# A change to a kernel

A Trainium2 kernel in raw Bass. Each change is traced through the code before it is run; then its result is given, and at the end why.

## The inputs

The reference program's inputs, by name, type and shape:

~~~text
L0_attn_x: float32 [2, 1024, 256]
L0_attn_W_in: float32 [1344, 256]
L0_attn_conv_w: float32 [768, 4]
L0_attn_dt_bias: float32 [64]
L0_attn_A_log: float32 [64]
L0_attn_D: float32 [64]
L0_attn_norm_w: float32 [512]
L0_attn_W_out: float32 [256, 512]
L0_ffn_w_gate: float32 [256, 8]
L0_ffn_w_gate_up: float32 [8, 256, 256]
L0_ffn_w_down: float32 [8, 128, 256]
L0_ffn_w_sh_gate_up: float32 [256, 1024]
L0_ffn_w_sh_down: float32 [512, 256]
L1_attn_w_qkv: float32 [768, 256]
L1_attn_b_qkv: float32 [768]
L1_attn_w_out: float32 [256, 256]
L1_attn_b_out: float32 [256]
L1_ffn_w1: float32 [1024, 256]
L1_ffn_b1: float32 [1024]
L1_ffn_w2: float32 [256, 1024]
L1_ffn_b2: float32 [256]
L2_attn_ln_scale: float32 [256]
L2_attn_ln_bias: float32 [256]
L2_attn_mix_k: float32 [256]
L2_attn_mix_v: float32 [256]
L2_attn_mix_r: float32 [256]
L2_attn_time_first: float32 [256]
L2_attn_time_decay: float32 [256]
L2_attn_Wk: float32 [256, 256]
L2_attn_Wv: float32 [256, 256]
L2_attn_Wr: float32 [256, 256]
L2_attn_Wo: float32 [256, 256]
L2_ffn_wq_gate: int32 [704, 256]
L2_ffn_s_gate: float32 [704]
L2_ffn_wq_up: int32 [704, 256]
L2_ffn_s_up: float32 [704]
L2_ffn_wq_down: int32 [256, 704]
L2_ffn_s_down: float32 [256]
L3_attn_ln1_g: float32 [256]
L3_attn_ln1_b: float32 [256]
L3_attn_ln2_g: float32 [256]
L3_attn_ln2_b: float32 [256]
L3_attn_tm_g: float32 [256]
L3_attn_tm_b: float32 [256]
L3_attn_time_decay: float32 [256]
L3_attn_time_first: float32 [256]
L3_attn_Wk: float32 [256, 256]
L3_attn_Wv: float32 [256, 256]
L3_attn_Wr: float32 [256, 256]
L3_attn_Wo: float32 [256, 256]
L3_attn_bo: float32 [256]
L3_attn_cm_g: float32 [256]
L3_attn_cm_b: float32 [256]
L3_attn_Wck: float32 [256, 1024]
L3_attn_Wcv: float32 [1024, 256]
L3_attn_Wcr: float32 [256, 256]
L3_ffn_router_weight: float32 [8, 256]
L3_ffn_router_bias: float32 [8]
L3_ffn_gate_up_proj: float32 [8, 256, 512]
L3_ffn_gate_up_proj_bias: float32 [8, 512]
L3_ffn_down_proj: float32 [8, 256, 256]
L3_ffn_down_proj_bias: float32 [8, 256]
~~~

## The kernel

This version passes the check below. Parts that the changes do not touch are left out, as marked.

~~~python
from contextlib import ExitStack
import concourse.bass as bass
from concourse import mybir
from concourse.alu_op_type import AluOpType as ALU
F32 = mybir.dt.float32
I32 = mybir.dt.int32
ACT = mybir.ActivationFunctionType
AX = mybir.AxisListType
P = 128
BATCH, SEQ, DIM = 2, 1024, 256
TOKENS = BATCH * SEQ
TILES = TOKENS // P
GROUP = 512
GT = GROUP // P
HALVES = SEQ // GROUP
DK = DIM // P
# ... lines 17 to 21 left out
SHARED = 4
# ... lines 23 to 32 left out
    at, found = 0, {}
# ... lines 34 to 40 left out
class Event:
    def __init__(self, sem, per, credit=0, base=0):
        self.sem, self.per, self.credit, self.base = sem, per, credit, base
    def grant(self, eng):
        eng.sem_inc(self.sem, self.credit)
    def done(self, trip, n=None):
        n = self.per - 1 if n is None else n
        return self.base + self.credit + trip * self.per + n + 1
    def room(self, trip, n=0):
        return self.base + trip * self.per + n + 1
# ... lines 51 to 54 left out
    def wait_room(self, pe, trip, n):
        pe.wait_ge(self.freed.sem, self.freed.room(trip, n))
    def wait_filled(self, eng, trip, n):
        eng.wait_ge(self.filled.sem, self.filled.done(trip, n))
# ... lines 59 to 63 left out
def layer0(nc, mem, ctx, io):
    sb, ps, sem = mem.scoped(ctx, "l0")
    RING = 4
    x, ident, ones = mem.x, mem.ident, mem.ones
    col, row = mem.col, mem.l0_row
    w = mem.l0
    before = sb("before", [P, 1, P])
    after = sb("after", [P, P])
    lower = mem.lower
    exp_a = sb("exp_a", [P, HEADS])
    stats = sb("stats", [P, TILES, 6])
    moments = sb("moments", [P, TILES, 2])
    rstd = sb("rstd", [P, TILES])
    xnT = sb("xnT", [P, DK, GROUP])
# ... lines 78 to 80 left out
    hT = sb("hT", [P, L0_UNITS, GROUP])
# ... lines 82 to 101 left out
    xn = r[:, 0:2, :, :].rearrange("p a h i -> p (a h i)").rearrange("p (t d) -> p t d", t=GT)
    sg = e[:, 0:2, :, :].rearrange("p a h i -> p a (h i)")
# ... lines 104 to 109 left out
    bank = [ps(f"l0_b{i}", [P, GROUP]) for i in range(8)]
# ... lines 111 to 123 left out
    moments_ready = Event(sem("l0_moments_ready"), 1)
    rstd_ready = Event(sem("l0_rstd_ready"), 1)
    xn_ready = Event(sem("l0_xn_ready"), 1)
# ... lines 127 to 132 left out
    silu_ready = Event(sem("l0_silu_ready"), L0_UNITS)
# ... lines 134 to 171 left out
    def _(pe):
        def mm(out, lhsT, rhs, start=True, stop=True, **kw):
            return nc.tensor.matmul(out, lhsT, rhs, start=start, stop=stop, **kw)
        def down(g, n):
# ... lines 176 to 194 left out
        with pe.Fori(0, BATCH) as b:
            with pe.Fori(0, HALVES) as half:
# ... lines 197 to 209 left out
                for t in range(GT):
                    for k in range(DK):
                        xt = xnT[:, k, t * P:(t + 1) * P]
                        mm(bank[7][:, 8 * t:8 * t + 8], xt, w.router[:, k, :], k == 0, k == DK - 1)
                    for k in range(DK):
                        xt = xnT[:, k, t * P:(t + 1) * P]
# ... lines 216 to 250 left out
                def b_and_cb(c):
                    tok = slice(c * P, (c + 1) * P)
# ... lines 253 to 264 left out
                for c in range(NCH):
                    tok = slice(c * P, (c + 1) * P)
# ... lines 267 to 382 left out
    def _(pool):
# ... lines 384 to 393 left out
        with pool.Fori(0, BATCH) as b:
            with pool.Fori(0, HALVES) as half:
                g = b * HALVES + half
                pool.wait_ge(a_ready.sem, a_ready.done(g))
                def out_scale(c):
                    pool.wait_ge(ssq_ready.sem, ssq_ready.done(g, c))
                    nc.gpsimd.tensor_tensor(yr[:, 1:2], yr[:, 0:1], mem.neg_half[:, 0:1], ALU.pow).then_inc(
# ... lines 401 to 415 left out
    def _(dve):
        def down_add(g, n):
# ... lines 418 to 420 left out
            for i, t in enumerate(tiles):
                xt = x[:, g * GT + t, :]
                scale = comb[:, t, u - SHARED:u - SHARED + 1] if u >= SHARED else 1.0
# ... lines 424 to 430 left out
        def out_add(g, c):
            dve.drain()
            dve.wait_ge(yr_ready.sem, yr_ready.done(g, c))
            xt = x[:, g * GT + c, :]
# ... lines 435 to 450 left out
        dve.wait_ge(mem.x_ready, 16 * (TILES // GT))
# ... lines 452 to 457 left out
        nc.vector.tensor_scalar(moments[:, :, 1], moments[:, :, 1], 1e-5, None, ALU.add).then_inc(
            moments_ready.sem, 1)
        dve.wait_ge(rstd_ready.sem, 1)
        with dve.Fori(0, BATCH) as b:
# ... lines 462 to 464 left out
            with dve.Fori(0, HALVES) as half:
# ... lines 466 to 470 left out
                last.then_inc(xn_ready.sem, 1)
# ... lines 472 to 519 left out
                for u in range(L0_UNITS):
# ... lines 521 to 523 left out
                    dve.wait_ge(silu_ready.sem, silu_ready.done(g, u))
                    nc.vector.tensor_tensor(hT[:, u, :], sg[:, u % 2, :], bank[5][:, :], ALU.mult).then_inc(
# ... lines 526 to 551 left out
                def finish_y(c):
                    tok = slice(c * P, (c + 1) * P)
# ... lines 554 to 560 left out
                    nc.vector.tensor_tensor(yg[:, :, :], yg[:, :, :], zs[:, :, tok], ALU.mult).then_inc(
# ... lines 562 to 603 left out
class Jobs:
# ... lines 605 to 619 left out
    def bank(self, job):
        return self.banks[:, self.place[job][0], :]
    def wait_room(self, pe, trip, job):
        b, n = self.place[job]
        pe.wait_ge(self.freed[b].sem, self.freed[b].room(trip, n))
    def fill(self, last, job):
        last.then_inc(self.filled[self.place[job][0]].sem, 1)
    def wait_filled(self, eng, trip, job):
        b, n = self.place[job]
        eng.wait_ge(self.filled[b].sem, self.filled[b].done(trip, n))
    def free(self, last, job):
        last.then_inc(self.freed[self.place[job][0]].sem, 1)
HB_TILES = SEQ // P
FFN_BLK = 8
BIT_EPS = 1e-8
def layer1(nc, mem, ctx, io):
    sb, ps, sem = mem.scoped(ctx, "l1")
    x, ident, ones, col, row, w = mem.x, mem.ident, mem.ones, mem.col, mem.row, mem.l1
    stats = sb("stats", [P, GT, 6])
    moments = sb("moments", [P, GT, 2])
    rstd = sb("rstd", [P, GT])
    xn = sb("xn", [P, GT, DIM])
    xnT = sb("xnT", [P, DK, GROUP])
# ... lines 643 to 645 left out
    hT = sb("hT", [P, FFN_BLK, GROUP])
# ... lines 647 to 658 left out
    at = 0
# ... lines 660 to 677 left out
    jobs = Jobs(mem, banks, BATCH, order)
    moments_ready = Event(sem("l1_moments_ready"), HALVES)
    rstd_ready = Event(sem("l1_rstd_ready"), HALVES)
    xn_ready = Event(sem("l1_xn_ready"), HALVES)
# ... lines 682 to 686 left out
    h_ready = Event(sem("l1_h_ready"), FFN_BLK * HALVES)
# ... lines 688 to 701 left out
    def _(pe):
        def mm(out, lhsT, rhs, start=True, stop=True):
            return nc.tensor.matmul(out, lhsT, rhs, start=start, stop=stop)
# ... lines 705 to 708 left out
        with pe.Fori(0, BATCH) as b:
            for hf in range(HALVES):
                pe.wait_ge(xn_ready.sem, xn_ready.done(b, hf))
# ... lines 712 to 714 left out
                        last = nc.tensor.transpose(jobs.bank(("xnT", hf, k))[:, t * P:(t + 1) * P],
                                                   xn[:, t, k * P:(k + 1) * P], ident[:, :])
# ... lines 717 to 740 left out
                pe.wait_ge(h_ready.sem, h_ready.done(b, (hf + 1) * FFN_BLK - 1))
# ... lines 742 to 790 left out
    def _(act):
        with act.Fori(0, BATCH) as b:
            for hf in range(HALVES):
                half = slice(hf * GROUP, (hf + 1) * GROUP)
                jobs.wait_filled(act, b, ("xnT", hf, 1))
                nc.scalar.activation(xnT[:, 1, :], jobs.bank(("xnT", hf, 1)), ACT.Copy).then_inc(xnT_act.sem, 1)
                jobs.free(act.drain(), ("xnT", hf, 1))
                for name, dst, base in (("k", kT, 2), ("q", qT, 0)):
                    for m in range(DK):
                        jobs.wait_filled(act, b, (name, hf, m))
                        nc.scalar.activation(dst[:, m, half], jobs.bank((name, hf, m)), ACT.Identity,
                                             bias=col("b_qkv", base + m)).then_inc(kq_ready.sem, 1)
                        jobs.free(act.drain(), (name, hf, m))
                for f in range(FFN_BLK):
                    jobs.wait_filled(act, b, ("f", hf, f))
                    nc.scalar.activation(hT[:, f, :], jobs.bank(("f", hf, f)), ACT.Gelu,
                                         bias=col("b1", f)).then_inc(h_ready.sem, 1)
                    jobs.free(act.drain(), ("f", hf, f))
            def turn(qt):
                jobs.wait_filled(act, b, ("t", qt, 1))
                if qt % GT == 0 and qt > 0:
                    jobs.wait_filled(act, b, ("c", qt // GT - 1, 1))
                at = (qt % GT) * P
                nc.scalar.activation(pT[:, GT:, at:at + P],
                                     jobs.bank(("t", qt, 1)).rearrange("p (t q) -> p t q", t=GT),
                                     ACT.Copy).then_inc(pT_act.sem, 1)
                jobs.free(act.drain(), ("t", qt, 1))
            def context(hf):
                for k in range(DK):
                    jobs.wait_filled(act, b, ("c", hf, k))
                    nc.scalar.activation(cT[:, k, :], jobs.bank(("c", hf, k)), ACT.Copy).then_inc(c_ready.sem, 1)
                    jobs.free(act.drain(), ("c", hf, k))
            for qt in range(HB_TILES):
# ... lines 824 to 831 left out
                for i in range(2):
                    jobs.free(act.drain(), ("s", qt, i))
# ... lines 834 to 840 left out
    def _(pool):
# ... lines 842 to 844 left out
        with pool.Fori(0, BATCH) as b:
            for hf in range(HALVES):
                pool.wait_ge(moments_ready.sem, moments_ready.done(b, hf))
                nc.gpsimd.tensor_tensor(rstd[:, :], moments[:, :, 1], mem.neg_half[:, 0:GT], ALU.pow).then_inc(
                    rstd_ready.sem, 1)
                pool.wait_ge(xn_ready.sem, xn_ready.done(b, hf))
                xg = x[:, bass.ds(b * HB_TILES + hf * GT, GT), :]
                nc.gpsimd.tensor_tensor(xg, xg, spread(bias_row[:, :], 1, GT), ALU.add).then_inc(bias_added.sem, 1)
    @block.vector
    def _(dve):
# ... lines 855 to 877 left out
        with dve.Fori(0, BATCH) as b:
            for hf in range(HALVES):
# ... lines 880 to 886 left out
                nc.vector.tensor_scalar(moments[:, :, 1], moments[:, :, 1], 1e-5, None, ALU.add).then_inc(
                    moments_ready.sem, 1)
                dve.wait_ge(rstd_ready.sem, rstd_ready.done(b, hf))
# ... lines 890 to 892 left out
                last.then_inc(xn_ready.sem, 1)
                jobs.wait_filled(dve, b, ("xnT", hf, 0))
                nc.vector.tensor_copy(xnT[:, 0, :], jobs.bank(("xnT", hf, 0))).then_inc(xnT_dve.sem, 1)
                jobs.free(dve.drain(), ("xnT", hf, 0))
                for t in range(GT // 2):
# ... lines 898 to 902 left out
                    jobs.free(dve.drain(), ("v", hf, t))
                dve.wait_ge(bias_added.sem, bias_added.done(b, hf))
                for t in range(GT // 2):
                    jobs.wait_filled(dve, b, ("d", hf, t))
                    xt = x[:, bass.ds(t0 + 2 * t, 2), :]
                    last = nc.vector.tensor_tensor(xt, xt, jobs.bank(("d", hf, t)).rearrange(
                        "p (t d) -> p t d", t=2), ALU.add)
                    jobs.free(last, ("d", hf, t))
            def turn(qt):
                jobs.wait_filled(dve, b, ("t", qt, 0))
                if qt % GT == 0 and qt > 0:
                    jobs.wait_filled(dve, b, ("c", qt // GT - 1, 1))
                at = (qt % GT) * P
                nc.vector.tensor_copy(pT[:, 0:GT, at:at + P],
                                      jobs.bank(("t", qt, 0)).rearrange("p (t q) -> p t q", t=GT)).then_inc(
                    pT_dve.sem, 1)
                jobs.free(dve.drain(), ("t", qt, 0))
            def project(hf):
# ... lines 921 to 923 left out
                for t in range(GT // 2):
                    jobs.wait_filled(dve, b, ("o", hf, t))
                    for i in range(2):
                        xt = x[:, b * HB_TILES + hf * GT + 2 * t + i, :]
                        last = nc.vector.scalar_tensor_tensor(
                            out=xt, in0=jobs.bank(("o", hf, t))[:, i * DIM:(i + 1) * DIM],
                            scalar=rsum[:, 2 * t + i:2 * t + i + 1], in1=xt, op0=ALU.mult, op1=ALU.add)
                    jobs.free(last, ("o", hf, t))
            for qt in range(HB_TILES):
# ... lines 933 to 939 left out
                if qt > 0:
                    turn(qt - 1)
                if qt % GT == 0 and qt > 0:
                    project(qt // GT - 1)
            turn(HB_TILES - 1)
            project(HALVES - 1)
            dve.drain()
QH = 704
Q_BLK = -(-QH // P)
ZERO_POINT = 128.0
P_START = 1.0 - 1e30
def q_rows(u):
    return min(P, QH - u * P)
# ... lines 953 to 961 stand in the diff
    keep = sb("keep", [P, 3, DK])
    part = sb("part", [P, DK, GROUP])
    x2 = part[:, :, :].rearrange("p a n -> p (a n)").rearrange("p (t d) -> p t d", t=GT)
# ... lines 965 to 976 left out
    e2v = xn[:, :, :].rearrange("p t d -> p (t d)").rearrange("p (a n) -> p a n", a=DK)
    rw = c2v
# ... lines 979 to 992 stand in the diff
    skip_added = Event(sem("l2_skip_added"), 1)
    mix_ready = Event(sem("l2_mix_ready"), 3)
# ... lines 995 to 1002 left out
    silu_ready = Event(sem("l2_silu_ready"), Q_BLK)
    h_ready = Event(sem("l2_h_ready"), Q_BLK, credit=2)
# ... lines 1005 to 1012 left out
    def _(pe):
        def mm(out, lhsT, rhs, start=True, stop=True):
            return nc.tensor.matmul(out, lhsT, rhs, start=start, stop=stop)
        def turn(g, name, src):
            for k in range(DK):
                jobs.wait_room(pe, g, (name, k))
                for t in range(GT):
                    last = nc.tensor.transpose(jobs.bank((name, k))[:, t * P:(t + 1) * P],
                                               src[:, t, k * P:(k + 1) * P], ident[:, :])
                jobs.fill(last, (name, k))
        pe.wait_ge(weights_ready, 1)
# ... lines 1024 to 1034 stand in the diff
                        for k in range(DK):
# ... lines 1036 to 1061 stand in the diff
        act.wait_ge(mem.col_ready, 16)
        nc.scalar.activation(wdec[:, :], mem.cols[:, COL_AT["time_decay"]:COL_AT["time_decay"] + DK],
                             ACT.Exp).then_inc(decay_exp, 1)
# ... lines 1065 to 1078 stand in the diff
                        nc.scalar.activation(dst[:, n, :], jobs.bank((name, n)), ACT.Copy).then_inc(kvr_ready.sem, 1)
                        jobs.free(act.drain(), (name, n))
                for n in range(DK):
                    jobs.wait_filled(act, g, ("r", n))
                    nc.scalar.activation(rr[:, n, :], jobs.bank(("r", n)), ACT.Sigmoid).then_inc(kvr_ready.sem, 1)
                    jobs.free(act.drain(), ("r", n))
# ... lines 1085 to 1109 stand in the diff
                    arg_pool.sem, 1)
                pool.wait_ge(q_ready.sem, q_ready.done(g))
                nc.gpsimd.tensor_tensor(e1[:, :, :], pmax[:, :, 0:GROUP], q[:, :, :], ALU.subtract).then_inc(
                    arg_pool.sem, 1)
                pool.wait_ge(exp_ready.sem, exp_ready.done(g, 2))
                nc.gpsimd.tensor_tensor(e2v[:, :, :], e2[:, :, :], vv[:, :, :], ALU.mult).then_inc(e2v_ready.sem, 1)
    @block.vector
# ... lines 1117 to 1122 stand in the diff
        for lo, hi, rows in ((0, Q_BLK - 1, P), (Q_BLK - 1, Q_BLK, q_rows(Q_BLK - 1))):
            d = w.down[0:rows, lo:hi, :]
            nc.vector.tensor_scalar(d, d.bitcast(I32), ZERO_POINT, None, ALU.subtract)
        dve.wait_ge(mem.row_ready, 16)
        dve.drain()
        for lo, hi, rows in ((0, Q_BLK - 1, P), (Q_BLK - 1, Q_BLK, q_rows(Q_BLK - 1))):
            d = w.down[0:rows, lo:hi, :]
            nc.vector.tensor_tensor(d, d, spread(row("s_down"), 1, hi - lo)[0:rows], ALU.mult)
        dve.drain().then_inc(weights_ready, 1)
# ... lines 1132 to 1137 stand in the diff
        with dve.Fori(0, BATCH) as b:
            nc.vector.memset(x2T[:, :, 0:1], 0.0)
            nc.vector.memset(pmax[:, :, 0:1], P_START)
            nc.vector.memset(num[:, :, 0:1], 0.0)
            nc.vector.memset(den[:, :, 0:1], 0.0)
# ... lines 1143 to 1167 stand in the diff
                jobs.free(dve.drain(), ("x2T", 0))
                dve.wait_ge(xT_act.sem, xT_act.done(g))
                for i, name in enumerate(("mix_k", "mix_v", "mix_r")):
                    for k in range(DK):
                        nc.vector.tensor_scalar(part[:, k, :], x2T[:, k, 0:GROUP], keep[:, i, k:k + 1], None, ALU.mult)
                    dve.drain()
                    for k in range(DK):
                        last = nc.vector.scalar_tensor_tensor(out=mixed[:, i, k, :], in0=x2T[:, k, 1:],
                                                              scalar=col(name, k), in1=part[:, k, :],
# ... lines 1177 to 1183 stand in the diff
                                                 initial=pmax[:, k, 0:1], op0=ALU.add, op1=ALU.max)
                dve.drain().then_inc(max_ready.sem, 1)
                for k in range(DK):
                    nc.vector.scalar_tensor_tensor(out=c1[:, k, :], in0=pmax[:, k, 0:GROUP], scalar=wdec[:, k:k + 1],
                                                   in1=pmax[:, k, 1:], op0=ALU.add, op1=ALU.subtract)
                dve.drain().then_inc(arg_dve.sem, 1)
                for k in range(DK):
                    nc.vector.scalar_tensor_tensor(out=q[:, k, :], in0=kk[:, k, :], scalar=col("time_first", k),
                                                   in1=pmax[:, k, 0:GROUP], op0=ALU.add, op1=ALU.max)
                dve.drain().then_inc(q_ready.sem, 1)
                for k in range(DK):
                    nc.vector.scalar_tensor_tensor(out=e2[:, k, :], in0=kk[:, k, :], scalar=col("time_first", k),
                                                   in1=q[:, k, :], op0=ALU.add, op1=ALU.subtract)
# ... lines 1197 to 1201 left out
                    nc.vector.tensor_tensor_scan(den[:, k, 1:], c1[:, k, :], c2[:, k, :], initial=den[:, k, 0:1],
                                                 op0=ALU.mult, op1=ALU.add)
                dve.drain()
# ... lines 1205 to 1211 stand in the diff
                nc.vector.tensor_tensor(c2v[:, :, :], e1[:, :, :], num[:, :, 0:GROUP], ALU.mult)
                nc.vector.tensor_tensor(c1[:, :, :], c1[:, :, :], e2[:, :, :], ALU.add)
                dve.drain()
                nc.vector.scalar_tensor_tensor(out=c2[:, :, :], in0=c1[:, :, :], scalar=0.0, in1=c1[:, :, :],
                                               op0=ALU.is_equal, op1=ALU.add)
# ... lines 1217 to 1222 stand in the diff
                dve.drain()
                nc.vector.tensor_tensor(c2v[:, :, :], c2v[:, :, :], c2[:, :, :], ALU.mult)
                for s in (pmax, num, den):
# ... lines 1226 to 1247 stand in the diff
I_BLK = 2
CM_BLK = 8
def layer3(nc, mem, ctx, io):
    sb, ps, sem = mem.scoped(ctx, "l3")
    x, ident, ones, col, row, w = mem.x, mem.ident, mem.ones, mem.col, mem.row, mem.l3
    stats = sb("stats", [P, GT, 6])
    moments = sb("moments", [P, GT, 2])
    rstd = sb("rstd", [P, GT])
    xn = sb("xn", [P, HB_TILES, DIM])
    tmp = sb("tmp", [P, GT, DIM])
    xnT = sb("xnT", [P, DK, SEQ])
# ... lines 1259 to 1267 left out
    hT = sb("hT", [P, 2, I_BLK, GROUP])
    x2 = sb("x2", [P, GT, DIM])
# ... lines 1270 to 1288 left out
    N_UNITS = HALVES * N_EXP
    PLAN = [("norm_x", 0), ("norm_l", 0), ("hidden", 0), ("norm_m", 0), ("activate", 0)]
    extra = {1: [("mix", 0), ("norm_x", 1)], 2: [("norm_l", 1)], 3: [("norm_m", 1)], 4: [("turn_l", 1)],
             5: [("mix", 1)], 6: [("time_row", 0)], 7: [("turn", 0)], 8: [("norm_c", 0)],
             9: [("turn_c", 0), ("bias", 0)], 10: [("kc", 0)], 11: [("vc", 0), ("turn", 1)], 12: [("norm_c", 1)],
# ... lines 1294 to 1325 left out
    jobs = Jobs(mem, banks, BATCH, [(n, i % 8) for i, n in enumerate(names)])
    norm_steps = [(step, n) for step, n in PLAN if step in ("norm_x", "norm_l", "norm_m", "turn", "norm_c")]
    norm_at = {step: i for i, step in enumerate(norm_steps)}
    NORMS = len(norm_steps)
    moments_ready = Event(sem("l3_moments_ready"), NORMS)
    rstd_ready = Event(sem("l3_rstd_ready"), NORMS)
    xn_ready = Event(sem("l3_xn_ready"), HALVES)
# ... lines 1333 to 1345 left out
    h_ready = Event(sem("l3_h_ready"), N_UNITS)
# ... lines 1347 to 1361 left out
    def _(pe):
        def mm(out, lhsT, rhs, start=True, stop=True):
            return nc.tensor.matmul(out, lhsT, rhs, start=start, stop=stop)
        def turn(b, name, hf, src, t0):
            for k in range(DK):
                jobs.wait_room(pe, b, (name, hf, k))
                for t in range(GT):
                    last = nc.tensor.transpose(jobs.bank((name, hf, k))[:, t * P:(t + 1) * P],
                                               src[:, t0 + t, k * P:(k + 1) * P], ident[:, :])
                jobs.fill(last, (name, hf, k))
        def norm_x(b, hf):
            pe.wait_ge(xn_ready.sem, xn_ready.done(b, hf))
# ... lines 1374 to 1398 left out
        def hidden(b, n):
            hf, e = n // N_EXP, n % N_EXP
            for m in range(I_BLK):
                for name, base in (("g", 0), ("u", I_BLK * P)):
                    jobs.wait_room(pe, b, (name, n, m))
                    c0 = base + m * P
                    for k in range(DK):
                        last = mm(jobs.bank((name, n, m)), w.gate_up[:, e * DK + k, c0:c0 + P],
                                  xnT[:, k, hf * GROUP:(hf + 1) * GROUP], k == 0, k == DK - 1)
                    jobs.fill(last, (name, n, m))
        def down(b, n):
            e = n % N_EXP
            pe.wait_ge(h_ready.sem, h_ready.done(b, n))
# ... lines 1412 to 1493 left out
    def _(act):
# ... lines 1495 to 1498 left out
        def norm_x(b, hf):
            half = slice(hf * GROUP, (hf + 1) * GROUP)
            jobs.wait_filled(act, b, ("xnT", hf, 1))
            nc.scalar.activation(xnT[:, 1, half], jobs.bank(("xnT", hf, 1)), ACT.Copy).then_inc(xnT_act.sem, 1)
            jobs.free(act.drain(), ("xnT", hf, 1))
# ... lines 1504 to 1506 left out
        def turn_l(b, hf):
# ... lines 1508 to 1512 left out
            nc.scalar.activation(xlT[:, 1, 1:], jobs.bank(("xl", hf, 1)), ACT.Identity, bias=col("tm_b", 1),
                                 scale=col("tm_g", 1)).then_inc(xlT_act.sem, 1)
            jobs.free(act.drain(), ("xl", hf, 1))
        def mix(b, hf):
            half = slice(hf * GROUP, (hf + 1) * GROUP)
            for n in range(DK):
                jobs.wait_filled(act, b, ("r", hf, n))
                nc.scalar.activation(rT[:, n, half], jobs.bank(("r", hf, n)), ACT.Sigmoid).then_inc(r_ready.sem, 1)
                jobs.free(act.drain(), ("r", hf, n))
        def hidden(b, n):
            for m in range(I_BLK):
                act.wait_ge(g_ready.sem, g_ready.done(b, n * I_BLK + m))
                nc.scalar.activation(s_[:, m, :], g_[:, m, :], ACT.Sigmoid, scale=ALPHA).then_inc(s_ready.sem, 1)
        def turn(b, hf):
            act.wait_ge(u_row_ready.sem, u_row_ready.done(b))
            if hf == 1:
                jobs.wait_filled(act, b, ("to", 0, GT // 2 - 1))
            for k in range(DK):
                last = nc.scalar.activation(toT[:, k, :], rT[:, k, hf * GROUP:(hf + 1) * GROUP], ACT.Copy,
                                            scale=ucol[:, k:k + 1])
            last.then_inc(to_ready.sem, 1)
        def turn_c(b, hf):
            jobs.wait_filled(act, b, ("xc", hf, 1))
            nc.scalar.activation(xcT[:, 1, 1:], jobs.bank(("xc", hf, 1)), ACT.Identity, bias=col("cm_b", 1),
                                 scale=col("cm_g", 1)).then_inc(xcT_act.sem, 1)
            jobs.free(act.drain(), ("xc", hf, 1))
        def channel_in(b, hf):
            for t in range(GT // 2):
# ... lines 1541 to 1543 left out
                jobs.free(act.drain(), ("rc", hf, t))
            for f in range(CM_BLK):
                jobs.wait_filled(act, b, ("kc", hf, f))
                nc.scalar.activation(kcT[:, f, :], jobs.bank(("kc", hf, f)), ACT.Relu).then_inc(relu_ready.sem, 1)
                jobs.free(act.drain(), ("kc", hf, f))
# ... lines 1549 to 1557 left out
    def _(pool):
        nc.gpsimd.iota(xnT[:, 0, :], pattern=[[-1, SEQ]], base=SEQ - 1, channel_multiplier=0,
                       allow_small_or_imprecise_dtypes=True).then_inc(steps_ready, 1)
        def power(b, n):
            pool.wait_ge(moments_ready.sem, moments_ready.done(b, n))
            nc.gpsimd.tensor_tensor(rstd[:, :], moments[:, :, 1], mem.neg_half[:, 0:GT], ALU.pow).then_inc(
                rstd_ready.sem, 1)
        def one_norm(step):
            return lambda b, hf: power(b, norm_at[step, hf])
        def hidden(b, n):
            for m in range(I_BLK):
                i = n * I_BLK + m
                pool.wait_ge(s_ready.sem, s_ready.done(b, i))
                nc.gpsimd.tensor_tensor(gs[:, m, :], g_[:, m, :], s_[:, m, :], ALU.mult).then_inc(gs_ready.sem, 1)
# ... lines 1572 to 1585 left out
    def _(dve):
        def normalise(b, n, src, dst, eps):
# ... lines 1588 to 1593 left out
            nc.vector.tensor_scalar(moments[:, :, 1], moments[:, :, 1], eps, None, ALU.add).then_inc(
                moments_ready.sem, 1)
            dve.wait_ge(rstd_ready.sem, rstd_ready.done(b, n))
# ... lines 1597 to 1606 left out
        def norm_x(b, hf):
            t0, half = hf * GT, slice(hf * GROUP, (hf + 1) * GROUP)
            normalise(b, norm_at["norm_x", hf], lambda t: x[:, b * HB_TILES + t0 + t, :], lambda t: xn[:, t0 + t, :],
                      1e-5).then_inc(xn_ready.sem, 1)
            jobs.wait_filled(dve, b, ("xnT", hf, 0))
            nc.vector.tensor_copy(xnT[:, 0, half], jobs.bank(("xnT", hf, 0))).then_inc(xnT_dve.sem, 1)
            jobs.free(dve.drain(), ("xnT", hf, 0))
# ... lines 1614 to 1622 left out
        def norm_m(b, hf):
# ... lines 1624 to 1629 left out
            nc.vector.tensor_tensor(lg[:, :, :], lg[:, :, :], spread(lmax[:, :], 2, N_EXP), ALU.subtract).then_inc(
# ... lines 1631 to 1638 left out
        def turn_l(b, hf):
# ... lines 1640 to 1643 left out
            jobs.free(dve.drain(), ("xl", hf, 0))
# ... lines 1645 to 1663 left out
        def mix(b, hf):
            half = slice(hf * GROUP, (hf + 1) * GROUP)
            dve.drain()
            for k in range(DK):
# ... lines 1668 to 1671 left out
                jobs.free(dve.drain(), ("v", hf, k))
        def hidden(b, n):
            e = n % N_EXP
            for m in range(I_BLK):
                jobs.wait_filled(dve, b, ("g", n, m))
                nc.vector.tensor_scalar(g_[:, m, :], jobs.bank(("g", n, m)), col("eb_gate", I_BLK * e + m), LIMIT,
                                        ALU.add, ALU.min).then_inc(g_ready.sem, 1)
                jobs.free(dve.drain(), ("g", n, m))
                jobs.wait_filled(dve, b, ("u", n, m))
                nc.vector.tensor_scalar(u_[:, m, :], jobs.bank(("u", n, m)), up_bias[:, I_BLK * e + m:I_BLK * e + m + 1],
                                        LIMIT + 1.0, ALU.add, ALU.min)
                jobs.free(dve.drain(), ("u", n, m))
        def activate(b, n):
# ... lines 1685 to 1688 left out
            last.then_inc(h_ready.sem, 1)
            dve.drain()
        def down(b, n):
            hf, e = n // N_EXP, n % N_EXP
            for t in range(GT // 2):
                jobs.wait_filled(dve, b, ("d", n, t))
                for i in range(2):
                    tile = hf * GT + 2 * t + i
                    xt = x[:, b * HB_TILES + tile, :]
# ... lines 1698 to 1702 left out
        def time_row(b, _):
# ... lines 1704 to 1708 left out
            jobs.free(dve.drain(), "time_row")
        def turn(b, hf):
            for t in range(GT // 2):
                jobs.wait_filled(dve, b, ("to", hf, t))
                t0 = hf * GT + 2 * t
                last = nc.vector.tensor_tensor(x2[:, 2 * t:2 * t + 2, :], xn[:, t0:t0 + 2, :],
                                               jobs.bank(("to", hf, t)).rearrange("p (t d) -> p t d", t=2), ALU.add)
                jobs.free(last, ("to", hf, t))
            dve.drain()
            normalise(b, norm_at["turn", hf], lambda t: x2[:, t, :], lambda t: tmp[:, t, :], L3_EPS)
            affine(tmp[:, :, :], "ln2_g", "ln2_b")
        def norm_c(b, hf):
            xg = x[:, bass.ds(b * HB_TILES + hf * GT, GT), :]
            nc.vector.tensor_tensor(xg, xg, x2[:, :, :], ALU.add)
            normalise(b, norm_at["norm_c", hf], lambda t: tmp[:, t, :], lambda t: tmp[:, t, :], L3_EPS).then_inc(xc_ready.sem, 1)
        def turn_c(b, hf):
# ... lines 1725 to 1727 left out
            jobs.free(dve.drain(), ("xc", hf, 0))
        def channel_out(b, hf):
            xg = x[:, bass.ds(b * HB_TILES + hf * GT, GT), :]
# ... lines 1731 to 1741 left out
        def bias(b, hf):
            jobs.wait_filled(dve, b, ("ct", hf))
            nc.vector.tensor_copy(combT[:, :], jobs.bank(("ct", hf))[0:N_EXP, :]).then_inc(combT_ready.sem, 1)
            jobs.free(dve.drain(), ("ct", hf))
            for t in range(GT // 2):
                jobs.wait_filled(dve, b, ("db", hf, t))
                xt = x[:, bass.ds(b * HB_TILES + hf * GT + 2 * t, 2), :]
# ... lines 1749 to 1775 left out
        self.region, self.at = region, 0
# ... lines 1777 to 1780 left out
class Memory(Named):
# ... lines 1782 to 1785 left out
        def sb(name, shape, dt=F32):
            return ctx.enter_context(nc.sbuf_tensor(f"{prefix}_{name}", shape, dt))
        def ps(name, shape, dt=F32):
            return ctx.enter_context(nc.psum_tensor(name, shape, dt))
        def sem(name):
            return self.ctx.enter_context(nc.semaphore(name))
        return sb, ps, sem
    def after_l0(self):
        sb, _, sem = self.scoped(self.ctx, "mid")
        self.rows = sb("vector_rows", [P, N_ROWS])
# ... lines 1796 to 1799 left out
        w.gate, w.up = [take(DK, QH) for _ in range(2)]
        w.down = take(Q_BLK, DIM)
        w.sem = sem("w_l2")
# ... lines 1803 to 1806 left out
        w.sem, w.loads = sem("w_l3"), 10
        take = Taker(self.region_a)
        w.gate_up = take(N_EXP * DK, 2 * I_BLK * P)
        w.down = take(N_EXP * I_BLK, DIM)
# ... lines 1811 to 1816 left out
    def load_l2(self, sp, io):
# ... lines 1818 to 1822 left out
        down = w.down.bitcast(I32)
# ... lines 1824 to 1838 left out
    def col(self, name, n=0):
        at = COL_AT[name] + n
        return self.cols[:, at:at + 1]
    def l0_row(self, name):
        at = L0_ROW_AT[name]
        return self.l0_rows[:, at:at + dict(L0_ROWS)[name]]
    def row(self, name):
        at = ROW_AT[name]
        return self.rows[:, at:at + dict(ROWS)[name]]
def start_up(nc, mem, ctx, io):
    sb, _, sem = mem.scoped(mem.ctx, "all")
    mem.x = sb("x", [P, TILES, DIM])
    mem.ident = sb("ident", [P, P])
    mem.ones = sb("ones", [P, P])
    mem.neg_half = sb("neg_half", [P, TILES])
    mem.lower = sb("lower", [P, N_EXP, N_EXP])
    mem.cols = sb("cols", [P, N_COLS])
    mem.l0_rows = sb("l0_rows", [P, N_L0_ROWS])
    mem.x_ready, mem.col_ready = sem("x_ready"), sem("col_ready")
    mem.l0_row_ready, mem.row_ready = sem("l0_row_ready"), sem("row_ready")
    mem.const_ready, mem.n_const = sem("const_ready"), 1
    mem.region_a = sb("region_a", [P, 13088])
    mem.region_b = sb("region_b", [P, 6144])
# ... lines 1862 to 1867 left out
    w.down = take(L0_UNITS, DIM)
# ... lines 1869 to 1875 left out
    l1.sem = sem("w_l1")
# ... lines 1877 to 1880 left out
        at = i * 512 + u * P
# ... lines 1882 to 1917 left out
    sem = mem.ctx.enter_context(nc.semaphore("out_written"))
# ... lines 1919 to 1927 left out
        mem = Memory(nc, whole)
# ... lines 1929 to 1938 left out
def lay_out(v):
# ... lines 1940 to 1944 left out
    def rows(*parts):
# ... lines 1946 to 1999 left out
~~~

## The check

Each version is built for the chip and then run in the instruction-level simulator with its race detector on. The run must end, and the outputs must be finite and agree with the reference within bounds. A version can fail by a data race, a semaphore race, a deadlock, NaN or inf, wrong values, a read of memory that it has not written, or a refusal by the build. The simulator fills memory that was never written with NaN and refuses most reads of bytes that still belong to an earlier tile.

## Change 1, to the kernel above

~~~diff
--- before.py
+++ after.py
@@ -953,9 +953,11 @@
 def layer2(nc, mem, ctx, io):
     sb, ps, sem = mem.scoped(ctx, "l2")
     x, ident, ones, col, row, w = mem.x, mem.ident, mem.ones, mem.col, mem.row, mem.l2
-    stats = sb("stats", [P, GT, 6])
-    moments = sb("moments", [P, 2, GT, 2])
-    rstd = sb("rstd", [P, 2, GT])
+    stats = sb("stats", [P, TILES, 6])
+    moments = sb("moments", [P, TILES, 2])
+    rstd = sb("rstd", [P, TILES])
+    moments2 = sb("moments2", [P, GT, 2])
+    rstd2 = sb("rstd2", [P, GT])
     xn = sb("xn", [P, GT, DIM])
     xnT = sb("xnT", [P, DK, GROUP])
     x2T = sb("x2T", [P, DK, 1 + GROUP])
@@ -979,14 +981,18 @@
     sg = sb("sg", [P, 2, GROUP])
     hT = sb("hT", [P, Q_BLK, GROUP])
     banks = ps("l2_banks", [P, 8, GROUP])
-    names = [("xnT", k) for k in range(DK)] + [("x2T", k) for k in range(DK)]
-    names += [(n, k) for n in ("k", "v", "r") for k in range(DK)]
-    for u in range(Q_BLK):
-        names += [("g", u), ("u", u)]
-    names += [("o", t) for t in range(GT // 2)]
+    ORDER = ["xnT", 0, 1, "x2T", 2, "k", "v", "r", 3, 4, 5, "down", "o"]
+    names = []
+    for part_ in ORDER:
+        if isinstance(part_, int):
+            names += [("g", part_), ("u", part_)]
+        else:
+            names += [(part_, k) for k in range(2)]
     jobs = Jobs(mem, banks, BATCH * HALVES, [(n, i % 8) for i, n in enumerate(names)])
-    moments_ready = Event(sem("l2_moments_ready"), 2)
-    rstd_ready = Event(sem("l2_rstd_ready"), 2)
+    moments_ready = Event(sem("l2_moments_ready"), 1)
+    rstd_ready = Event(sem("l2_rstd_ready"), 1)
+    moments2_ready = Event(sem("l2_moments2_ready"), 1)
+    rstd2_ready = Event(sem("l2_rstd2_ready"), 1)
     xn_ready = Event(sem("l2_xn_ready"), 2)
     xT_dve = Event(sem("l2_xT_dve"), 2)
     xT_act = Event(sem("l2_xT_act"), 2)
@@ -1024,11 +1030,15 @@
         with pe.Fori(0, BATCH) as b:
             with pe.Fori(0, HALVES) as half:
                 g = b * HALVES + half
-                pe.wait_ge(xn_ready.sem, xn_ready.done(g, 0))
-                turn(g, "xnT", xn)
-                pe.wait_ge(xn_ready.sem, xn_ready.done(g, 1))
-                turn(g, "x2T", x2)
-                for i, (name, m) in enumerate((("k", w.k), ("v", w.v), ("r", w.r))):
+                def hidden(u):
+                    rows = q_rows(u)
+                    for name, m in (("g", w.gate), ("u", w.up)):
+                        jobs.wait_room(pe, g, (name, u))
+                        for k in range(DK):
+                            last = mm(jobs.bank((name, u))[0:rows, :], m[:, k, u * P:u * P + rows], xnT[:, k, :],
+                                      k == 0, k == DK - 1)
+                        jobs.fill(last, (name, u))
+                def time_mix(i, name, m):
                     pe.wait_ge(mix_ready.sem, mix_ready.done(g, i))
                     for n in range(DK):
                         jobs.wait_room(pe, g, (name, n))
@@ -1036,26 +1046,38 @@
                             last = mm(jobs.bank((name, n)), m[:, k, n * P:(n + 1) * P], mixed[:, i, k, :],
                                       k == 0, k == DK - 1)
                         jobs.fill(last, (name, n))
-                for u in range(Q_BLK):
-                    rows = q_rows(u)
-                    for name, m in (("g", w.gate), ("u", w.up)):
-                        jobs.wait_room(pe, g, (name, u))
-                        for k in range(DK):
-                            last = mm(jobs.bank((name, u))[0:rows, :], m[:, k, u * P:u * P + rows], xnT[:, k, :],
-                                      k == 0, k == DK - 1)
-                        jobs.fill(last, (name, u))
+                pe.wait_ge(xn_ready.sem, xn_ready.done(g, 0))
+                turn(g, "xnT", xn)
+                pe.wait_ge(xT_dve.sem, xT_dve.done(g, 0))
+                pe.wait_ge(xT_act.sem, xT_act.done(g, 0))
+                hidden(0)
+                hidden(1)
+                pe.wait_ge(xn_ready.sem, xn_ready.done(g, 1))
+                turn(g, "x2T", x2)
+                hidden(2)
+                time_mix(0, "k", w.k)
+                time_mix(1, "v", w.v)
+                time_mix(2, "r", w.r)
+                for u in range(3, Q_BLK):
+                    hidden(u)
                 pe.wait_ge(h_ready.sem, h_ready.done(g))
+                for t in range(GT // 2):
+                    jobs.wait_room(pe, g, ("down", t))
+                    for i in range(2):
+                        out = jobs.bank(("down", t))[:, i * DIM:(i + 1) * DIM]
+                        tok = slice((2 * t + i) * P, (2 * t + i + 1) * P)
+                        for u in range(Q_BLK):
+                            rows = q_rows(u)
+                            last = mm(out, hT[0:rows, u, tok], w.down[0:rows, u, :], u == 0, u == Q_BLK - 1)
+                    jobs.fill(last, ("down", t))
                 pe.wait_ge(rw_ready.sem, rw_ready.done(g))
                 for t in range(GT // 2):
                     jobs.wait_room(pe, g, ("o", t))
                     for i in range(2):
                         out = jobs.bank(("o", t))[:, i * DIM:(i + 1) * DIM]
                         tok = slice((2 * t + i) * P, (2 * t + i + 1) * P)
-                        for u in range(Q_BLK):
-                            rows = q_rows(u)
-                            mm(out, hT[0:rows, u, tok], w.down[0:rows, u, :], u == 0, False)
                         for k in range(DK):
-                            last = mm(out, rw[:, k, tok], w.o[:, k, :], False, k == DK - 1)
+                            last = mm(out, rw[:, k, tok], w.o[:, k, :], k == 0, k == DK - 1)
                     jobs.fill(last, ("o", t))
     @block.scalar
     def _(act):
@@ -1065,14 +1087,24 @@
         with act.Fori(0, BATCH) as b:
             with act.Fori(0, HALVES) as half:
                 g = b * HALVES + half
+                def silu(u):
+                    rows = q_rows(u)
+                    jobs.wait_filled(act, g, ("g", u))
+                    act.wait_ge(h_ready.sem, h_ready.room(g, u))
+                    nc.scalar.activation(sg[0:rows, u % 2, :], jobs.bank(("g", u))[0:rows, :], ACT.Silu,
+                                         scale=col("s_gate", u)[0:rows, :]).then_inc(silu_ready.sem, 1)
+                    jobs.free(act.drain(), ("g", u))
                 jobs.wait_filled(act, g, ("xnT", 1))
                 nc.scalar.activation(xnT[:, 1, :], jobs.bank(("xnT", 1)), ACT.Copy).then_inc(xT_act.sem, 1)
                 jobs.free(act.drain(), ("xnT", 1))
+                silu(0)
+                silu(1)
                 jobs.wait_filled(act, g, ("x2T", 1))
                 act.wait_ge(reset_done.sem, reset_done.done(b))
                 nc.scalar.activation(x2T[:, 1, 1:], jobs.bank(("x2T", 1)), ACT.Identity, bias=col("ln_bias", 1),
                                      scale=col("ln_scale", 1)).then_inc(xT_act.sem, 1)
                 jobs.free(act.drain(), ("x2T", 1))
+                silu(2)
                 for name, dst in (("k", kk), ("v", vv)):
                     for n in range(DK):
                         jobs.wait_filled(act, g, (name, n))
@@ -1085,25 +1117,20 @@
                 for buf, event, n in ((c1, arg_dve, 0), (c2, arg_pool, 0), (e2, arg_dve, 1), (e1, arg_pool, 1)):
                     act.wait_ge(event.sem, event.done(g, n))
                     nc.scalar.activation(buf[:, :, :], buf[:, :, :], ACT.Exp).then_inc(exp_ready.sem, 1)
-                for u in range(Q_BLK):
-                    rows = q_rows(u)
-                    jobs.wait_filled(act, g, ("g", u))
-                    act.wait_ge(h_ready.sem, h_ready.room(g, u))
-                    nc.scalar.activation(sg[0:rows, u % 2, :], jobs.bank(("g", u))[0:rows, :], ACT.Silu,
-                                         scale=col("s_gate", u)[0:rows, :]).then_inc(silu_ready.sem, 1)
-                    jobs.free(act.drain(), ("g", u))
+                for u in range(3, Q_BLK):
+                    silu(u)
     @block.gpsimd
     def _(pool):
+        pool.wait_ge(moments_ready.sem, 1)
+        nc.gpsimd.tensor_tensor(rstd[:, :], moments[:, :, 1], mem.neg_half[:, :], ALU.pow).then_inc(rstd_ready.sem, 1)
         with pool.Fori(0, BATCH) as b:
             with pool.Fori(0, HALVES) as half:
                 g = b * HALVES + half
-                for i in range(2):
-                    pool.wait_ge(moments_ready.sem, moments_ready.done(g, i))
-                    nc.gpsimd.tensor_tensor(rstd[:, i, :], moments[:, i, :, 1], mem.neg_half[:, 0:GT],
-                                            ALU.pow).then_inc(rstd_ready.sem, 1)
-                    if i == 1:
-                        xg = x[:, bass.ds(g * GT, GT), :]
-                        nc.gpsimd.tensor_tensor(xg, xg, xn[:, :, :], ALU.add).then_inc(skip_added.sem, 1)
+                pool.wait_ge(moments2_ready.sem, moments2_ready.done(g))
+                nc.gpsimd.tensor_tensor(rstd2[:, :], moments2[:, :, 1], mem.neg_half[:, 0:GT], ALU.pow).then_inc(
+                    rstd2_ready.sem, 1)
+                xg = x[:, bass.ds(g * GT, GT), :]
+                nc.gpsimd.tensor_tensor(xg, xg, xn[:, :, :], ALU.add).then_inc(skip_added.sem, 1)
                 pool.wait_ge(kvr_ready.sem, kvr_ready.done(g, 3))
                 pool.wait_ge(max_ready.sem, max_ready.done(g))
                 nc.gpsimd.tensor_tensor(c2[:, :, :], kk[:, :, :], pmax[:, :, 1:], ALU.subtract).then_inc(
@@ -1117,6 +1144,14 @@
     def _(dve):
         jobs.grant(dve)
         h_ready.grant(dve)
+        for t in range(TILES):
+            nc.vector.bn_stats(stats[:, t, :], x[:, t, :])
+        dve.drain()
+        for t in range(TILES):
+            nc.vector.bn_aggr(moments[:, t, :], stats[:, t, :])
+        dve.drain()
+        nc.vector.tensor_scalar(moments[:, :, 1], moments[:, :, 1], 1e-5, None, ALU.add).then_inc(
+            moments_ready.sem, 1)
         dve.wait_ge(w.sem, 16 * 8)
         for part_ in (w.gate, w.up):
             nc.vector.tensor_scalar(part_, part_.bitcast(I32), ZERO_POINT, None, ALU.subtract)
@@ -1132,6 +1167,7 @@
         mix0 = COL_AT["mix_k"]
         nc.vector.tensor_scalar(keep[:, :, :].rearrange("p a b -> p (a b)"), mem.cols[:, mix0:mix0 + 3 * DK],
                                 -1.0, 1.0, ALU.mult, ALU.add)
+        dve.wait_ge(rstd_ready.sem, 1)
         dve.wait_ge(decay_exp, 1)
         nc.vector.tensor_scalar(wdec[:, :], wdec[:, :], -1.0, None, ALU.mult)
         dve.drain()
@@ -1143,25 +1179,46 @@
             dve.drain().then_inc(reset_done.sem, 1)
             with dve.Fori(0, HALVES) as half:
                 g = b * HALVES + half
-                for i in range(2):
-                    for t in range(GT):
-                        nc.vector.bn_stats(stats[:, t, :], x[:, g * GT + t, :] if i == 0 else xn[:, t, :])
+                def hidden(u):
+                    rows = q_rows(u)
+                    jobs.wait_filled(dve, g, ("u", u))
+                    dve.wait_ge(silu_ready.sem, silu_ready.done(g, u))
+                    nc.vector.scalar_tensor_tensor(out=hT[0:rows, u, :], in0=jobs.bank(("u", u))[0:rows, :],
+                                                   scalar=col("s_up", u)[0:rows, :], in1=sg[0:rows, u % 2, :],
+                                                   op0=ALU.mult, op1=ALU.mult).then_inc(h_ready.sem, 1)
+                    jobs.free(dve.drain(), ("u", u))
+                def add(name):
+                    for t in range(GT // 2):
+                        jobs.wait_filled(dve, g, (name, t))
+                        xt = x[:, bass.ds(g * GT + 2 * t, 2), :]
+                        last = nc.vector.tensor_tensor(xt, xt, jobs.bank((name, t)).rearrange(
+                            "p (t d) -> p t d", t=2), ALU.add)
+                        jobs.free(last, (name, t))
                     dve.drain()
-                    for t in range(GT):
-                        nc.vector.bn_aggr(moments[:, i, t, :], stats[:, t, :])
-                    dve.drain()
-                    nc.vector.tensor_scalar(moments[:, i, :, 1], moments[:, i, :, 1], 1e-5, None,
-                                            ALU.add).then_inc(moments_ready.sem, 1)
-                    dve.wait_ge(rstd_ready.sem, rstd_ready.done(g, i))
-                    for t in range(GT):
-                        src, dst = (x[:, g * GT + t, :], xn) if i == 0 else (xn[:, t, :], x2)
-                        last = nc.vector.tensor_scalar(dst[:, t, :], src, moments[:, i, t, 0:1],
-                                                       rstd[:, i, t:t + 1], ALU.subtract, ALU.mult)
-                    last.then_inc(xn_ready.sem, 1)
-                    dve.drain()
+                for t in range(GT):
+                    at = g * GT + t
+                    last = nc.vector.tensor_scalar(xn[:, t, :], x[:, at, :], moments[:, at, 0:1],
+                                                   rstd[:, bass.ds(at, 1)], ALU.subtract, ALU.mult)
+                last.then_inc(xn_ready.sem, 1)
+                dve.drain()
+                for t in range(GT):
+                    nc.vector.bn_stats(stats[:, t, :], xn[:, t, :])
+                dve.drain()
+                for t in range(GT):
+                    nc.vector.bn_aggr(moments2[:, t, :], stats[:, t, :])
+                dve.drain()
+                nc.vector.tensor_scalar(moments2[:, :, 1], moments2[:, :, 1], 1e-5, None, ALU.add).then_inc(
+                    moments2_ready.sem, 1)
                 jobs.wait_filled(dve, g, ("xnT", 0))
                 nc.vector.tensor_copy(xnT[:, 0, :], jobs.bank(("xnT", 0))).then_inc(xT_dve.sem, 1)
                 jobs.free(dve.drain(), ("xnT", 0))
+                dve.wait_ge(rstd2_ready.sem, rstd2_ready.done(g))
+                for t in range(GT):
+                    last = nc.vector.tensor_scalar(x2[:, t, :], xn[:, t, :], moments2[:, t, 0:1], rstd2[:, t:t + 1],
+                                                   ALU.subtract, ALU.mult)
+                last.then_inc(xn_ready.sem, 1)
+                dve.drain()
+                hidden(0)
                 jobs.wait_filled(dve, g, ("x2T", 0))
                 nc.vector.tensor_scalar(x2T[:, 0, 1:], jobs.bank(("x2T", 0)), col("ln_scale", 0), col("ln_bias", 0),
                                         ALU.mult, ALU.add).then_inc(xT_dve.sem, 1)
@@ -1177,7 +1234,10 @@
                                                               op0=ALU.mult, op1=ALU.add)
                     last.then_inc(mix_ready.sem, 1)
                     dve.drain()
+                    if i == 0:
+                        hidden(1)
                 nc.vector.tensor_copy(x2T[:, :, 0:1], x2T[:, :, GROUP:])
+                hidden(2)
                 dve.wait_ge(kvr_ready.sem, kvr_ready.done(g, 1))
                 for k in range(DK):
                     nc.vector.tensor_tensor_scan(pmax[:, k, 1:], wdec[:, k:k + 1].broadcast_to([P, GROUP]), kk[:, k, :],
@@ -1205,7 +1265,8 @@
                 for k in range(DK):
                     nc.vector.tensor_tensor_scan(num[:, k, 1:], c1[:, k, :], c2v[:, k, :], initial=num[:, k, 0:1],
                                                  op0=ALU.mult, op1=ALU.add)
-                dve.drain()
+                hidden(3)
+                hidden(4)
                 dve.wait_ge(exp_ready.sem, exp_ready.done(g, 3))
                 nc.vector.tensor_tensor(c1[:, :, :], e1[:, :, :], den[:, :, 0:GROUP], ALU.mult)
                 dve.drain()
@@ -1217,6 +1278,7 @@
                 dve.wait_ge(e2v_ready.sem, e2v_ready.done(g))
                 nc.vector.tensor_tensor(c2v[:, :, :], c2v[:, :, :], e2v[:, :, :], ALU.add)
                 dve.drain()
+                hidden(5)
                 nc.vector.reciprocal(c2[:, :, :], c2[:, :, :])
                 nc.vector.scalar_tensor_tensor(out=c2v[:, :, :], in0=c1[:, :, :], scalar=0.0, in1=c2v[:, :, :],
                                                op0=ALU.not_equal, op1=ALU.mult)
@@ -1226,22 +1288,9 @@
                     nc.vector.tensor_copy(s[:, :, 0:1], s[:, :, GROUP:])
                 dve.drain()
                 nc.vector.tensor_tensor(rw[:, :, :], c2v[:, :, :], rr[:, :, :], ALU.mult).then_inc(rw_ready.sem, 1)
-                for u in range(Q_BLK):
-                    rows = q_rows(u)
-                    jobs.wait_filled(dve, g, ("u", u))
-                    dve.wait_ge(silu_ready.sem, silu_ready.done(g, u))
-                    nc.vector.scalar_tensor_tensor(out=hT[0:rows, u, :], in0=jobs.bank(("u", u))[0:rows, :],
-                                                   scalar=col("s_up", u)[0:rows, :], in1=sg[0:rows, u % 2, :],
-                                                   op0=ALU.mult, op1=ALU.mult).then_inc(h_ready.sem, 1)
-                    jobs.free(dve.drain(), ("u", u))
                 dve.wait_ge(skip_added.sem, skip_added.done(g))
-                for t in range(GT // 2):
-                    jobs.wait_filled(dve, g, ("o", t))
-                    xt = x[:, bass.ds(g * GT + 2 * t, 2), :]
-                    last = nc.vector.tensor_tensor(xt, xt, jobs.bank(("o", t)).rearrange("p (t d) -> p t d", t=2),
-                                                   ALU.add)
-                    jobs.free(last, ("o", t))
-                dve.drain()
+                add("down")
+                add("o")
 L3_EPS = 1e-12
 LIMIT = 7.0
 ALPHA = 1.702
~~~

### Trace

1. Hunks in order.
 - Buffers: `stats`, `moments`, `rstd` grow to TILES=16; `moments2` and `rstd2` are new.
 - `names` gets a new bank order, `o` is split into `down` and `o`, and there are two more events.
 - PE: `hidden` and `time_mix` are interleaved; waits on `xT_dve` and `xT_act` are added; `down` and `o` become separate groups.
 - ACT: `silu(u)` is spread out.
 - Pool: one `rstd` power before the loop and one `rstd2` per trip.
 - DVE: statistics of all x come first; `hidden(0..5)` is spread out; a drain after the `num` scan is removed; `add("down")` and `add("o")` come at the end.

2. Banks. Q_BLK = ceil(704/128) = 6, q_rows(5) = 64. There are 26 names, with bank = i % 8:
 - bank 0: xnT0, g2, g3, o0; bank 1: xnT1, u2, u3, o1
 - bank 2: g0, k0, g4; bank 3: u0, k1, u4
 - bank 4: g1, v0, g5; bank 5: u1, v1, u5
 - bank 6: x2T0, r0, down0; bank 7: x2T1, r1, down1

 PE issues xnT, 0, 1, x2T, 2, k, v, r, 3, 4, 5, down, o, which is this list. Both pair members are DK = GT//2 = 2. Events are per bank through `self.place`, so the uneven 4/3 counts matter only to the left-out constructor, which already derives places from an order list.

3. Does a bank's room depend on something later? k0 needs g0 freed by `silu(0)`, and k1 needs u0 freed by DVE `hidden(0)`; both precede. v1 needs u1 freed by DVE `hidden(1)`, after mix 0. That needs u1 filled (PE before x2T) and `silu(1)` (ACT before x2T). r0 and r1 need the x2T evacuations. g3 needs `silu(2)`. u3 needs `hidden(2)`, which DVE runs before its `kvr_ready` wait. g4, u4, g5, u5 need k0, k1, v0, v1 freed by ACT. down needs r freed; o needs g3 and u3 freed. No backward wait remains here.

4. Start of a trip. DVE writes xn and posts `xn_ready` 0, then waits for xnT0 filled, copies and frees. PE needs only `xn_ready.done(g, 0)` for those transposes. `hidden(0)` on PE then waits `xT_dve.done(g, 0)` = 2g+1, posted by the DVE copy, and the same for ACT. DVE then waits `rstd2_ready`, posted by Pool after `moments2_ready`, which was posted earlier. `xn_ready` 1 is posted before DVE enters `hidden(0)`. PE can therefore proceed.

5. The sg slots. `h_ready` has credit 2 and per 6. `room(g, u)` = 6g+u+1. For g=0: u=0 and 1 need 1 and 2 (the credit); u=2 needs 3, which is `hidden(0)`; u=5 needs 6, which is `hidden(3)`. For g=1, u=0 needs 7 = credit plus five products, so u=4 of the last trip has left slot 0. On DVE, `hidden(0)` precedes anything that `silu(2)` delays. `hidden(3)` needs only `silu(3)`, which follows the four exps. Those exps need `arg_dve` 0 and 1 and `arg_pool` 0 and 1, all produced before the scans. `silu(5)` waits for `hidden(3)`, while `hidden(5)` comes later. The chain has no cycle, and the middle trips shift every count by 6.

6. hT and xnT reuse. DVE writes hT[0] in trip g+1 only after `add("down")` waited for both down fills, so PE has read hT. PE waits `h_ready.done(g)` = 8+6g, the full six products. xnT[:,1] is rewritten by ACT after the next xnT1 fill, behind u5 on PE. The Trainium skill's TensorE page states that MATMULs start and complete in program order, so u5's read is finished.

7. Does the alias `e2v` = xn clash? Pool writes it after `exp_ready.done(g, 2)`. DVE's x2 reads and PE's transposes come earlier: DVE drained after x2, and the x2T fill led through mix, k, v and exp; Pool's skip add comes before the c2 subtract that posts `arg_pool` 0, for which ACT waited before the exp that Pool waits for. Across the next trip, DVE waited `e2v_ready` and `skip_added` before writing xn. The alias x2 = part: DVE writes part only after x2T0 filled and `xT_act.done(g)`, so both PE transposes are done. `hidden(0)` does not touch part.

8. Statistics. DVE writes stats for 16 tiles, drains, aggregates, drains, then adds 1e-5 to column 1 and posts `moments_ready` = 1. Pool waits 1 and writes rstd [P,16] using `mem.neg_half` of [P, TILES]; shapes agree. DVE waits `rstd_ready` 1 before the loop. Are the statistics stale later? Trip g adds only to x tiles 4g..4g+3, which trip g alone normalises before Pool adds, so they still describe the x that is read. `moments[:, at, 0:1]` and `rstd[:, bass.ds(at, 1)]` are [P,1] pointers with the loop register; x is indexed by the same register form, and at runs 0..15.

9. moments2 and rstd2. `bn_aggr` is drained before the column-1 add. Pool reads column 1 after the semaphore. DVE reads column 0, drained. The next `bn_aggr` follows this trip's `rstd2_ready` wait, and Pool's next rstd2 write follows `moments2_ready` g+1, after the x2 drain. Pool's skip add also begins after `moments2_ready`, by when DVE's x read into xn was drained. Both hazards close.

10. The removed drain. After `tensor_tensor_scan(num...)` the next DVE work is `hidden(3)`, `hidden(4)`, each ending `jobs.free(dve.drain(), ("u", u))`. So num is complete before `c1 = e1 * den` overwrites c1 and before num is read. `hidden(5)` sits after a drain and before `reciprocal(c2)`, touching only hT, sg, the `s_up` column and a bank. `hidden(2)` drains the x2T column copy.

11. PSUM groups. Each `down` half runs u=0 start to u=5 stop; the second half's start clears the bank's bits, but the first half is finished and keeps its data, by the Trainium skill's PSUM page. `o` starts at k == 0. Sum of `down` and `o` onto x equals the former joint group. `add("down")` drains before `add("o")` rereads the same x; `skip_added` is waited before both. Partial block: hT[0:64] against w.down[0:64], with matching rows.

12. `weights_ready` gates PE before `hidden(0)`; `col_ready` gates ACT before `silu(0)`; DVE's columns follow `decay_exp`, which ACT posts after `col_ready`. Rows of sg and of the bank agree at 64. SBUF growth is 288+96+48 = 432 bytes per partition; the total cannot be formed from the printed lines. Two more semaphores are added.

13. Weighing: no unordered access, cycle, stale value or illegal operand was found. The riskiest new access is the early PE read of xnT in `hidden(0)`, closed by `pe.wait_ge(xT_dve.sem, xT_dve.done(g, 0))` with its ACT twin. The dropped drain is closed by those inside `hidden(3)` and `hidden(4)`. The remaining doubt is the buffers defined in left-out lines and the SBUF total. The forecast is a pass.

Verdict before the run: it passes the check (chance of passing: 87 in 100).

### Result

The version passed the check.

## Why change 1 passed

A near version failed with a data race:

~~~text
RaceCondition: Single-core race (core 0)
READ(l2_rstd) without proper synchronization with prior op WRITE(l2_rstd) which is Pool instruction #299, but this READ is only synchronized with Pool instructions through #298.
Prior Instruction I-4685 :  PL TensorTensor wait:S[l2_moments_ready]>=1 out=[dt.float32@l2_rstd_set:[[16, 128], [1, 16]]] in=[dt.float32@l2_moments_set+1:[[32, 128], [2, 16]], dt.float32@all_neg_half_set:[[16, 128], [1, 16]]] op=AluOpType.pow  update:S[l2_rstd_ready]++1
[cut]
~~~

From that version to this one:

~~~diff
--- before.py
+++ after.py
@@ -1168,4 +1168,5 @@
         nc.vector.tensor_scalar(keep[:, :, :].rearrange("p a b -> p (a b)"), mem.cols[:, mix0:mix0 + 3 * DK],
                                 -1.0, 1.0, ALU.mult, ALU.add)
+        dve.wait_ge(rstd_ready.sem, 1)
         dve.wait_ge(decay_exp, 1)
         nc.vector.tensor_scalar(wdec[:, :], wdec[:, :], -1.0, None, ALU.mult)
~~~

The easiest place to break is the one-off `rstd` handoff. Pool writes all 16 columns once, in the `pow` instruction that ends `.then_inc(rstd_ready.sem, 1)`, and DVE reads them in every trip as `rstd[:, bass.ds(at, 1)]`. The in-loop waits cannot cover this. The first xn write of trip 0 precedes `rstd2_ready`, and `decay_exp` is posted by ACT, which has waited only for `col_ready` and not for Pool's write, so it says nothing about that write. What orders the pair is `dve.wait_ge(rstd_ready.sem, 1)`, placed before the loop. One increment is the only one, so a value of 1 means the write is done, and every later trip is covered.

The near version differs by exactly that line. Its message names `READ(l2_rstd)` against the Pool write that carries `S[l2_rstd_ready]++1`, with the reader synchronized only through the instruction before it. The reader is not named; it is likely DVE's xn `tensor_scalar`. In the passing kernel before the change, `dve.wait_ge(rstd_ready.sem, rstd_ready.done(g, i))` protected the same read in each trip. The deciding rule, that a cross-engine read needs a wait that covers the producer's write, comes from the message and from the Trainium skill's architecture page on independent engines.

On a chip. No chip run of this version is shown, and a pass in the simulator leaves that open.

The trace in hindsight. The forecast was right. Step 8 decided it with "DVE waits `rstd_ready` 1 before the loop", though step 13 ranked the `xnT` read as riskiest.

Step 5: "all produced before the scans" is false. The `pmax` scan precedes `arg_dve` 0, and nothing printed puts `arg_pool` 1 before the `num` scan. Also false there: "`hidden(3)` needs only `silu(3)`"; it also waits for `("u", 3)` to be filled. Neither makes a cycle. Step 4's "PE needs only `xn_ready.done(g, 0)` for those transposes" is false in the same way: `turn` also waits for each bank's room with `jobs.wait_room`, and this makes no cycle either.

Step 12: "DVE's columns follow `decay_exp`" is false for `keep`, which reads `mem.cols` before that wait.

Step 2 rested on the left-out constructor, step 7 partly on left-out aliases. The pass settles the doubts about space and left-out buffers for the check.

To carry over. When a per-trip handoff between engines is hoisted to one computation before a loop, check that the consumer keeps a wait that covers the producer's write before its first read; a wait on a third engine that is not itself ordered behind the producer's write does not stand in for it.
